# A change to a kernel

A Trainium2 kernel in raw Bass. Each change is traced through the code before it is run; then its result is given, and at the end why.

## The inputs

From the reference program:

~~~python
kernel_name = 'mk_macaron_d1_jaxref_r8_a0e4fb'
~~~

The reference program's inputs, by name, type and shape:

~~~text
L0_attn_x: float32 [8, 512, 128]
L0_attn_wq: float32 [128, 128]
L0_attn_bq: float32 [128]
L0_attn_wk: float32 [128, 128]
L0_attn_bk: float32 [128]
L0_attn_wv: float32 [128, 128]
L0_attn_bv: float32 [128]
L0_attn_wo: float32 [128, 128]
L0_attn_bo: float32 [128]
L0_ffn_W_r: float32 [128, 128]
L0_ffn_W_k: float32 [128, 128]
L0_ffn_W_v: float32 [128, 128]
L0_ffn_mu_r: float32 [128]
L0_ffn_mu_k: float32 [128]
~~~

## The kernel

This version passes the check below. Lines that stand in the diff are not repeated here, as marked.

~~~python
import numpy as np
import concourse.bass as bass
# ... lines 3 to 10 stand in the diff
def macaron_block(nc: bass.Bass, x: bass.AP, weights: bass.AP, columns: bass.AP, rows: bass.AP, out: bass.AP):
    fp32 = mybir.dt.float32
    bf16 = mybir.dt.bfloat16
    ALU = mybir.AluOpType
    ACT = mybir.ActivationFunctionType
    B, S, D = x.shape
    P = 128
    T = S // P
    DH = D // HEADS
    assert D == P and S == 512
    UNITS = 3 * B
    MV = nc.vector.BN_AGGR_DIM
    def ffn(u):
        return 0 <= u < B or 2 * B <= u < UNITS
    def att(u):
        return B <= u < 2 * B
    def layers(u):
# ... lines 28 to 33 stand in the diff
            return ctx.enter_context(nc.sbuf_tensor(name, shape, dt))
        def sem(name):
            return ctx.enter_context(nc.semaphore(name))
# ... lines 37 to 44 stand in the diff
        ones = sb("ones", [P, 1])
# ... lines 46 to 62 stand in the diff
        kact = ring("kact", 2, [P, S])
        gate = ring("gate", 2, [P, T, D])
        gated = ring("gated", 2, [P, T, D])
        ek = ring("ek", 2, [P, T, D])
        rk = ring("rk", 2, [P, T, D])
        kf = ring("kf", 2, [P, T, D])
        eq = ring("eq", 2, [P, S])
# ... lines 70 to 76 stand in the diff
        den = ring("den", 2, [P, T, HEADS])
        z = ring("z", 2, [P, T, HEADS])
        z_wide = ring("z_wide", 2, [P, T, HEADS, DH])
        qzT = ring("qzT", 2, [P, S])
        bank = [ctx.enter_context(nc.psum_tensor(f"bank{i}", [P, 512], fp32)) for i in range(8)]
        bank_T = bank[0:2]
        bank_K, bank_R, bank_V = bank[2:4], bank[4:6], bank[6:8]
        bank_k, bank_q, bank_d, bank_z, bank_g, bank_o = bank[2:8]
        x_loaded = [sem(f"x_loaded{c}") for c in range(B)]
        consts_loaded = sem("consts_loaded")
        id_made = sem("id_made")
        masks_made = sem("masks_made")
        pool_step = sem("pool_step")
        bias_ready = sem("bias_ready")
        bias_step = sem("bias_step")
        setup_done = sem("setup_done")
        stats_done = sem("stats_done")
        mean_var_ready = sem("mean_var_ready")
        var_eps_done = sem("var_eps_done")
        rstd_ready = sem("rstd_ready")
# ... lines 97 to 103 stand in the diff
        r_ready = sem("r_ready")
        kpos_done = sem("kpos_done")
        kact_ready = sem("kact_ready")
        gate_ready = sem("gate_ready")
        v_ready = sem("v_ready")
        gated_ready = sem("gated_ready")
        x_gated = sem("x_gated")
        ak_ready = sem("ak_ready")
        aq_ready = sem("aq_ready")
        ek_ready = sem("ek_ready")
        eq_ready = sem("eq_ready")
        kf_ready = sem("kf_ready")
        qf_ready = sem("qf_ready")
        gram_ps_ready = sem("gram_ps_ready")
        ksum_ps_ready = sem("ksum_ps_ready")
        gram_ready = sem("gram_ready")
        ksum_ready = sem("ksum_ready")
        kvT_ps_ready = sem("kvT_ps_ready")
        kvT_ready = sem("kvT_ready")
        den_ps_ready = sem("den_ps_ready")
        den_done = sem("den_done")
        z_ready = sem("z_ready")
        z_wide_ready = sem("z_wide_ready")
        zT_ready = sem("zT_ready")
        kvo_ps_ready = sem("kvo_ps_ready")
        kvo_ready = sem("kvo_ready")
        qz_ready = sem("qz_ready")
        o_ready = sem("o_ready")
        x_attended = sem("x_attended")
        stored = sem("stored")
        N_CONST = 3
        STEPS = range(-4, UNITS + 1)
        block = ctx.enter_context(nc.Block())
        def tiles(ap):
            return ap.rearrange("(t p) d -> p t d", p=P)
        @block.sync
        def _(sp):
            for c in range(B):
                sp.dma_start(X[:, c], tiles(x[c])).then_inc(x_loaded[c], 16)
            for c in range(B):
                sp.wait_ge(x_gated, B + c + 1)
                sp.dma_start(tiles(out[c]), X[:, c]).then_inc(stored, 16)
            sp.wait_ge(stored, 16 * B)
        @block.gpsimd
        def _(pool):
            nc.gpsimd.memset(ident[:], 0.0).then_inc(pool_step, 1)
            nc.gpsimd.memset(minus_half[:], -0.5).then_inc(pool_step, 1)
            pool.wait_ge(pool_step, 2)
            nc.gpsimd.affine_select(out=ident[:], in_=ident[:], compare_op=ALU.not_equal, fill=1.0, base=0,
                                    pattern=[[-1, P]], channel_multiplier=1).then_inc(id_made, 1)
# ... lines 154 to 170 stand in the diff
            def masks():
                nc.gpsimd.memset(head_mask[:], 1.0).then_inc(pool_step, 1)
                nc.gpsimd.memset(head_of[:], 1.0).then_inc(pool_step, 1)
                pool.wait_ge(pool_step, 4)
                for lo in range(2):
                    base, sign = ((0, 1), (DH - 1, -1))[lo]
                    nc.gpsimd.affine_select(out=head_mask[:], in_=head_mask[:], compare_op=ALU.is_ge, fill=0.0,
                                            base=base, pattern=[[-sign * DH, HEADS], [0, DH]],
                                            channel_multiplier=sign).then_inc(masks_made, 1)
                    nc.gpsimd.affine_select(out=head_of[:], in_=head_of[:], compare_op=ALU.is_ge, fill=0.0,
# ... lines 181 to 211 stand in the diff
                if n > 2:
                    act.wait_ge(kact_ready, n - 2)
                nc.scalar.activation(kpos[u % 2][:], bank_K[u % 2][:], ACT.Relu).then_inc(kpos_done, 1)
            def square_k(u):
                n = layers(u)
                act.wait_ge(kpos_done, n)
                if n > 2:
                    act.wait_ge(v_ready, n - 2)
                nc.scalar.activation(kact[u % 2][:], kpos[u % 2][:], ACT.Square).then_inc(kact_ready, 1)
            def gate_of(u):
                n = layers(u)
                act.wait_ge(r_ready, n)
                if n > 2:
                    act.wait_ge(gated_ready, n - 2)
                nc.scalar.activation(gate[u % 2][:].rearrange("p t d -> p (t d)"), bank_R[u % 2][:], ACT.Tanh,
                                     scale=0.5).then_inc(gate_ready, 1)
            def features_k(u):
                n = atts(u)
                act.wait_ge(ak_ready, n)
                if n > 2:
                    act.wait_ge(kf_ready, n - 2)
                flat = [r[u % 2][:].rearrange("p t d -> p (t d)") for r in (ek, rk)]
                nc.scalar.activation(flat[0], bank_k[:], ACT.Exp)
                nc.scalar.activation(flat[1], bank_k[:], ACT.Relu).then_inc(ek_ready, 1)
            def features_q(u):
                n = atts(u)
                act.wait_ge(aq_ready, n)
                if n > 2:
                    act.wait_ge(qf_ready, n - 2)
                nc.scalar.activation(eq[u % 2][:], bank_q[:], ACT.Exp, bias=COL[:, BQ:BQ + 1])
                nc.scalar.activation(rq[u % 2][:], bank_q[:], ACT.Relu, bias=COL[:, BQ:BQ + 1]).then_inc(eq_ready, 1)
            def widen_z(u):
                n = atts(u)
                act.wait_ge(z_ready, n)
                if n > 2:
                    act.wait_ge(zT_ready, n - 2)
                nc.scalar.activation(z_wide[u % 2][:].rearrange("p t h e -> p (t h) e"),
                                     z[u % 2][:].rearrange("p t h -> p (t h)").unsqueeze(2).to_broadcast([P, T * HEADS, DH]),
                                     ACT.Copy).then_inc(z_wide_ready, 1)
            def take_gram(u):
# ... lines 252 to 286 stand in the diff
                r, c = u % 4, u % B
                if u < B:
                    dve.wait_ge(x_loaded[c], 16)
                elif u < 2 * B:
                    dve.wait_ge(x_gated, c + 1)
# ... lines 292 to 298 stand in the diff
                dve.wait_ge(stats_done, u + 1)
                for t in range(T):
                    last = nc.vector.bn_aggr(mean_var[r][:, t, :], stats[r][:, t, :])
                last.then_inc(mean_var_ready, 1)
            def normalize(u):
                r, c = u % 4, u % B
                dve.wait_ge(rstd_ready, u + 1)
                if u >= 4:
                    dve.wait_ge(t_ready, u - 3)
# ... lines 308 to 328 stand in the diff
                dve.wait_ge(gate_ready, n)
                if n > 2:
                    dve.wait_ge(x_gated, n - 2)
                nc.vector.scalar_tensor_tensor(out=gated[u % 2][:].rearrange("p t d -> p (t d)"),
                                               in0=gate[u % 2][:].rearrange("p t d -> p (t d)"), scalar=1.0,
                                               in1=bank_V[u % 2][:], op0=ALU.add, op1=ALU.mult).then_inc(gated_ready, 1)
            def features_k(u):
# ... lines 336 to 342 stand in the diff
                n = atts(u)
                dve.wait_ge(eq_ready, n)
                nc.vector.scalar_tensor_tensor(out=qfT[u % 2][:], in0=eq[u % 2][:], scalar=1.0, in1=rq[u % 2][:],
                                               op0=ALU.min, op1=ALU.add).then_inc(qf_ready, 1)
# ... lines 347 to 357 stand in the diff
                nc.vector.tensor_tensor(kvT[u % 2][:], bank_g[:, 0:D], head_mask[:].rearrange("p h e -> p (h e)"),
                                        ALU.mult).then_inc(kvT_ready, 1)
            def z_of(u):
                n = atts(u)
                dve.wait_ge(den_ps_ready, n)
                nc.vector.tensor_scalar(den[u % 2][:].rearrange("p t h -> p (t h)"), bank_d[:, 64:64 + T * HEADS],
                                        DEN_EPS, None, ALU.add).then_inc(den_done, 1)
                dve.wait_ge(den_done, n)
                nc.vector.reciprocal(z[u % 2][:], den[u % 2][:]).then_inc(z_ready, 1)
            def scale_q(u):
                n = atts(u)
                dve.wait_ge(zT_ready, n)
                nc.vector.tensor_tensor(qzT[u % 2][:], qfT[u % 2][:], bank_z[:], ALU.mult).then_inc(qz_ready, 1)
# ... lines 371 to 428 stand in the diff
            def ffn_k(u):
                n = layers(u)
                pe.wait_ge(xk_ready, n)
                if n > 2:
                    pe.wait_ge(kpos_done, n - 2)
                if u == 2 * B:
                    pe.wait_ge(ek_ready, B)
                if u == 2 * B + 1:
                    pe.wait_ge(eq_ready, B)
                nc.tensor.matmul(bank_K[u % 2][:], W[:, W_K, :], xkT[u % 2][:], start=True, stop=True).then_inc(k_ready, 1)
            def ffn_r(u):
                n = layers(u)
                pe.wait_ge(xr_ready, n)
                if n > 2:
                    pe.wait_ge(gate_ready, n - 2)
                if u == 2 * B:
                    pe.wait_ge(den_done, B)
                if u == 2 * B + 1:
                    pe.wait_ge(qz_ready, B)
                for t in range(T):
                    last = nc.tensor.matmul(bank_R[u % 2][:, t * P:(t + 1) * P], xrT[u % 2][:, t * P:(t + 1) * P],
                                            W[:, W_R, :], start=True, stop=True)
                last.then_inc(r_ready, 1)
            def ffn_v(u):
                n = layers(u)
                pe.wait_ge(kact_ready, n)
                if n > 2:
# ... lines 456 to 461 stand in the diff
                    last = nc.tensor.matmul(bank_V[u % 2][:, t * P:(t + 1) * P], kact[u % 2][:, t * P:(t + 1) * P],
                                            Wv4[:], start=True, stop=True)
# ... lines 464 to 485 stand in the diff
                if n == 1:
                    pe.wait_ge(gated_ready, B)
                    pe.wait_ge(gate_ready, B)
                if n > 1:
                    pe.wait_ge(kvo_ready, n - 1)
                for t in range(T):
# ... lines 492 to 512 stand in the diff
                last.then_inc(den_ps_ready, 1)
            def att_z(u):
                n = atts(u)
                pe.wait_ge(z_wide_ready, n)
                if n > 1:
                    pe.wait_ge(qz_ready, n - 1)
                for t in range(T):
                    last = nc.tensor.transpose(bank_z[:, t * P:(t + 1) * P],
                                               z_wide[u % 2][:, t].rearrange("p h e -> p (h e)"), ident[:])
                last.then_inc(zT_ready, 1)
            def att_kvo(u):
                n = atts(u)
                pe.wait_ge(kvT_ready, n)
                nc.tensor.matmul(bank_g[:, 0:D], kvT[u % 2][:], W[:, WO, :], start=True, stop=True).then_inc(kvo_ps_ready, 1)
            def att_out(u):
                n = atts(u)
                pe.wait_ge(kvo_ready, n)
# ... lines 530 to 556 stand in the diff
                    ffn_v(s)
# ... lines 558 to 563 stand in the diff
    from concourse.bass_utils import run_bass_kernel_spmd as run
    given = {k: np.ascontiguousarray(v) for k, v in inputs.items()}
    arrays = {
# ... lines 567 to 574 stand in the diff
    args = [nc.dram_tensor(k, v.shape, mybir.dt.from_np(v.dtype), kind="ExternalInput").ap() for k, v in arrays.items()]
    out = nc.dram_tensor("out", arrays["x"].shape, mybir.dt.float32, kind="ExternalOutput").ap()
    macaron_block(nc, *args, out)
    r = run(nc, [arrays], core_ids=[0])
    return r.results[0]["out"]
~~~

## The check

Each version is built for the chip and then run in the instruction-level simulator with its race detector on. The run must end, and the outputs must be finite and agree with the reference within bounds. A version can fail by a data race, a semaphore race, a deadlock, NaN or inf, wrong values, a read of memory that it has not written, or a refusal by the build. The simulator fills memory that was never written with NaN and refuses most reads of bytes that still belong to an earlier tile.

## Change 1, to the kernel above

~~~diff
--- before.py
+++ after.py
@@ -3,8 +3,8 @@
 from concourse import mybir
 from contextlib import ExitStack
 W_R, W_K, W_V, WQ, WK, WV, WO = range(7)
-MU_R, MU_K, BQ = range(3)
-BK, BV, BO = range(3)
+MU_R, MU_K, BQ, BV = range(4)
+BK, BO = range(2)
 HEADS = 16
 LN_EPS = 1e-5
 DEN_EPS = 1e-6
@@ -28,6 +28,8 @@
         return u + 1 if u < B else B if u < 2 * B else u + 1 - B
     def atts(u):
         return min(max(u + 1 - B, 0), B)
+    def act_tiles(u):
+        return range(1, T) if att(u) else range(2, T)
     ctx = ExitStack()
     with ctx:
         def sb(name, shape, dt=fp32):
@@ -37,8 +39,11 @@
         X = sb("X", [P, B, T, D])
         W = sb("W", [P, 7, D])
         Wv4 = sb("Wv4", [P, D])
-        COL = sb("COL", [P, 3])
-        ROW = sb("ROW", [P, 3, D])
+        COL = sb("COL", [P, 4])
+        ROW = sb("ROW", [P, 2, D])
+        prev_mu = sb("prev_mu", [P, 2])
+        bv_heads = sb("bv_heads", [P, D])
+        bv_wo = sb("bv_wo", [P, D])
         ident = sb("ident", [P, P])
         head_mask = sb("head_mask", [P, HEADS, DH])
         head_of = sb("head_of", [P, HEADS])
@@ -46,17 +51,17 @@
         minus_half = sb("minus_half", [P, T])
         third = sb("third", [P, P], bf16)
         bias_k = sb("bias_k", [P, T, D], bf16)
-        bias_o = sb("bias_o", [P, T, D], bf16)
-        part = [[sb(f"part{i}{n}", [P, D], bf16 if n < 2 else fp32) for n in range(4)] for i in range(2)]
+        part = [sb(f"part{n}", [P, D], bf16 if n < 2 else fp32) for n in range(4)]
         def ring(name, n, shape):
             return [sb(f"{name}{i}", shape) for i in range(n)]
         stats = ring("stats", 4, [P, T, nc.vector.BN_STATS_DIM])
         mean_var = ring("mean_var", 4, [P, T, MV])
         var_eps = ring("var_eps", 4, [P, T])
         rstd = ring("rstd", 4, [P, T])
+        neg_mean = ring("neg_mean", 4, [P, T])
+        shift = ring("shift", 4, [P, T])
         xn = ring("xn", 4, [P, T, D])
-        xnT = ring("xnT", 3, [P, 1 + S])
-        diff = ring("diff", 2, [P, S])
+        xnT = ring("xnT", 3, [P, S])
         xkT = ring("xkT", 2, [P, S])
         xrT = ring("xrT", 2, [P, S])
         kpos = ring("kpos", 2, [P, S])
@@ -70,7 +75,9 @@
         rq = ring("rq", 2, [P, S])
         qfT = ring("qfT", 2, [P, S])
         gram = ring("gram", 2, [P, D])
-        ksum_diag = ring("ksum_diag", 2, [P, D])
+        kf2 = ring("kf2", 2, [P, T // 2, D])
+        kf1 = ring("kf1", 2, [P, D])
+        ksum = ring("ksum", 2, [P, 1])
         ksum_head = ring("ksum_head", 2, [P, HEADS])
         kvT = ring("kvT", 2, [P, D])
         kvo = ring("kvo", 2, [P, D])
@@ -97,7 +104,14 @@
         xn_ready = sem("xn_ready")
         t_ready = sem("t_ready")
         xnT_ready = sem("xnT_ready")
-        diff_ready = sem("diff_ready")
+        mu_x_ready = sem("mu_x_ready")
+        shift_ready = sem("shift_ready")
+        xn_act_ready = sem("xn_act_ready")
+        bo_added = sem("bo_added")
+        kf2_done = sem("kf2_done")
+        kf1_ready = sem("kf1_ready")
+        bv_wo_ps_ready = sem("bv_wo_ps_ready")
+        bv_wo_ready = sem("bv_wo_ready")
         xk_ready = sem("xk_ready")
         xr_ready = sem("xr_ready")
         k_ready = sem("k_ready")
@@ -154,17 +168,30 @@
             def rstd_of(u):
                 r = u % 4
                 pool.wait_ge(mean_var_ready, u + 1)
+                if u >= 4:
+                    pool.wait_ge(xn_act_ready, u - 3)
                 nc.gpsimd.tensor_scalar(var_eps[r][:], mean_var[r][:, :, 1], 1.0, LN_EPS, ALU.mult,
                                         ALU.add).then_inc(var_eps_done, 1)
+                nc.gpsimd.tensor_scalar(neg_mean[r][:], mean_var[r][:, :, 0], -1.0, 0.0, ALU.mult, ALU.add)
                 pool.wait_ge(var_eps_done, u + 1)
                 nc.gpsimd.tensor_tensor(rstd[r][:], var_eps[r][:], minus_half[:], ALU.pow).then_inc(rstd_ready, 1)
-            def difference(u):
-                n = layers(u)
-                pool.wait_ge(xnT_ready, u + 1)
-                if n > 2:
-                    pool.wait_ge(xr_ready, n - 2)
-                nc.gpsimd.tensor_tensor(diff[u % 2][:], xnT[u % 3][:, 1:1 + S], xnT[u % 3][:, 0:S],
-                                        ALU.subtract).then_inc(diff_ready, 1)
+                pool.wait_ge(rstd_ready, u + 1)
+                nc.gpsimd.tensor_tensor(shift[r][:], neg_mean[r][:], rstd[r][:], ALU.mult).then_inc(shift_ready, 1)
+            def add_bo(u):
+                pool.wait_ge(xn_ready, u + 1)
+                pool.wait_ge(xn_act_ready, u + 1)
+                bo = ROW[:, BO, :].unsqueeze(1).to_broadcast([P, T, D])
+                nc.gpsimd.tensor_tensor(X[:, u % B], X[:, u % B], bo, ALU.add).then_inc(bo_added, 1)
+            def sum_kf(u):
+                n = atts(u)
+                k = kf[u % 2]
+                pool.wait_ge(kf_ready, n)
+                if n > 2:
+                    pool.wait_ge(ksum_ps_ready, n - 2)
+                nc.gpsimd.tensor_tensor(kf2[u % 2][:], k[:, 0:T // 2, :], k[:, T // 2:T, :], ALU.add).then_inc(kf2_done, 1)
+                pool.wait_ge(kf2_done, n)
+                nc.gpsimd.tensor_tensor(kf1[u % 2][:], kf2[u % 2][:, 0, :], kf2[u % 2][:, 1, :],
+                                        ALU.add).then_inc(kf1_ready, 1)
             def add_gated(u):
                 pool.wait_ge(gated_ready, layers(u))
                 nc.gpsimd.tensor_tensor(X[:, u % B], X[:, u % B], gated[u % 2][:], ALU.add).then_inc(x_gated, 1)
@@ -181,31 +208,47 @@
                                             base=base, pattern=[[-sign * DH, HEADS]],
                                             channel_multiplier=sign).then_inc(masks_made, 1)
                     pool.wait_ge(masks_made, 2 * lo + 2)
+            masks()
             for s in STEPS:
+                if att(s - 1):
+                    sum_kf(s - 1)
+                if ffn(s - 1):
+                    add_gated(s - 1)
                 if 0 <= s + 4 < UNITS:
                     rstd_of(s + 4)
                 if s == 0:
-                    masks()
-                if ffn(s + 2):
-                    difference(s + 2)
-                if ffn(s):
-                    add_gated(s)
+                    pool.wait_ge(consts_loaded, 16 * N_CONST)
+                if att(s + 2):
+                    add_bo(s + 2)
         @block.scalar
         def _(act):
             act.dma_start(COL[:], columns).then_inc(consts_loaded, 16)
             act.dma_start(W[:], weights.rearrange("(i p) d -> p i d", p=P)).then_inc(consts_loaded, 16)
             act.dma_start(ROW[:], rows.partition_broadcast(P)).then_inc(consts_loaded, 16)
+            def normalize(u):
+                r, c = u % 4, u % B
+                act.wait_ge(shift_ready, u + 1)
+                if u >= 4:
+                    act.wait_ge(t_ready, u - 3)
+                    if att(u - 4):
+                        act.wait_ge(gram_ps_ready, atts(u - 4))
+                for t in act_tiles(u):
+                    last = nc.scalar.activation(xn[r][:, t, :], X[:, c, t, :], ACT.Identity,
+                                                bias=shift[r][:, t:t + 1], scale=rstd[r][:, t:t + 1])
+                last.then_inc(xn_act_ready, 1)
             def take_xnT(u):
                 act.wait_ge(t_ready, u + 1)
-                if u == 0:
-                    act.wait_ge(setup_done, 1)
-                if u >= 3:
-                    v = u - 3
-                    if ffn(v):
-                        act.wait_ge(xr_ready, layers(v))
-                    else:
-                        act.wait_ge(aq_ready, atts(v))
-                nc.scalar.activation(xnT[u % 3][:, 1:1 + S], bank_T[u % 2][:], ACT.Copy).then_inc(xnT_ready, 1)
+                if att(u):
+                    if atts(u) > 3:
+                        act.wait_ge(aq_ready, atts(u) - 3)
+                    nc.scalar.activation(xnT[u % 3][:], bank_T[u % 2][:], ACT.Copy).then_inc(xnT_ready, 1)
+                else:
+                    if layers(u) > 2:
+                        act.wait_ge(k_ready, layers(u) - 2)
+                        act.wait_ge(r_ready, layers(u) - 2)
+                    nc.scalar.activation(xkT[u % 2][:], bank_T[u % 2][:], ACT.Copy, scale=COL[:, MU_K:MU_K + 1])
+                    nc.scalar.activation(xrT[u % 2][:], bank_T[u % 2][:], ACT.Copy,
+                                         scale=COL[:, MU_R:MU_R + 1]).then_inc(mu_x_ready, 1)
             def relu_k(u):
                 n = layers(u)
                 act.wait_ge(k_ready, n)
@@ -252,35 +295,26 @@
                 n = atts(u)
                 act.wait_ge(gram_ps_ready, n)
                 nc.scalar.activation(gram[u % 2][:], bank_g[:, 0:D], ACT.Copy).then_inc(gram_ready, 1)
-            def take_kvo(u):
-                n = atts(u)
-                act.wait_ge(kvo_ps_ready, n)
-                if n > 2:
-                    act.wait_ge(o_ready, n - 2)
-                nc.scalar.activation(kvo[u % 2][:], bank_g[:, 0:D], ACT.Copy).then_inc(kvo_ready, 1)
             for s in STEPS:
+                if s == -2:
+                    act.wait_ge(consts_loaded, 16 * N_CONST)
                 if ffn(s):
-                    if s == 0:
-                        act.wait_ge(consts_loaded, 16 * N_CONST)
                     relu_k(s)
                     square_k(s)
                     gate_of(s)
                 if att(s):
                     features_k(s)
-                if att(s - 1):
-                    widen_z(s - 1)
-                if att(s):
                     features_q(s)
-                if att(s - 1):
-                    take_kvo(s - 1)
                 if 0 <= s + 2 < UNITS:
                     take_xnT(s + 2)
                 if att(s):
                     take_gram(s)
+                if att(s - 1):
+                    widen_z(s - 1)
+                if 0 <= s + 3 < UNITS:
+                    normalize(s + 3)
         @block.vector
         def _(dve):
-            for r in range(3):
-                nc.vector.memset(xnT[r][:, 0:1], 0.0)
             nc.vector.memset(ones[:], 1.0)
             nc.vector.memset(third[:], 1.0 / 32).then_inc(setup_done, 1)
             def stats_of(u):
@@ -292,7 +326,7 @@
                 else:
                     dve.wait_ge(x_attended, c + 1)
                 if u >= 4:
-                    dve.wait_ge(rstd_ready, u - 3)
+                    dve.wait_ge(shift_ready, u - 3)
                 for t in range(T):
                     last = nc.vector.bn_stats(stats[r][:, t, :], X[:, c, t, :])
                 last.then_inc(stats_done, 1)
@@ -308,21 +342,19 @@
                     if att(u - 4):
                         dve.wait_ge(gram_ps_ready, atts(u - 4))
                 for t in range(T):
+                    if t in act_tiles(u):
+                        continue
                     last = nc.vector.tensor_scalar(xn[r][:, t, :], X[:, c, t, :], mean_var[r][:, t, 0:1],
                                                    rstd[r][:, t:t + 1], ALU.subtract, ALU.mult)
                 last.then_inc(xn_ready, 1)
             def mix(u):
                 n = layers(u)
-                prev = xnT[u % 3][:, 0:S]
-                dve.wait_ge(diff_ready, n)
-                if n > 2:
-                    dve.wait_ge(k_ready, n - 2)
-                nc.vector.scalar_tensor_tensor(out=xkT[u % 2][:], in0=diff[u % 2][:], scalar=COL[:, MU_K:MU_K + 1],
-                                               in1=prev, op0=ALU.mult, op1=ALU.add).then_inc(xk_ready, 1)
-                if n > 2:
-                    dve.wait_ge(r_ready, n - 2)
-                nc.vector.scalar_tensor_tensor(out=xrT[u % 2][:], in0=diff[u % 2][:], scalar=COL[:, MU_R:MU_R + 1],
-                                               in1=prev, op0=ALU.mult, op1=ALU.add).then_inc(xr_ready, 1)
+                dve.wait_ge(mu_x_ready, n)
+                prev = bank_T[u % 2][:, 0:S - 1]
+                for mixed, m, ready in ((xkT, MU_K, xk_ready), (xrT, MU_R, xr_ready)):
+                    rest = mixed[u % 2][:, 1:S]
+                    nc.vector.scalar_tensor_tensor(out=rest, in0=prev, scalar=prev_mu[:, m:m + 1], in1=rest,
+                                                   op0=ALU.mult, op1=ALU.add).then_inc(ready, 1)
             def gate_values(u):
                 n = layers(u)
                 dve.wait_ge(v_ready, n)
@@ -336,7 +368,8 @@
                 n = atts(u)
                 dve.wait_ge(ek_ready, n)
                 if n > 2:
-                    dve.wait_ge(ksum_ps_ready, n - 2)
+                    dve.wait_ge(gram_ps_ready, n - 2)
+                    dve.wait_ge(kf2_done, n - 2)
                 nc.vector.scalar_tensor_tensor(out=kf[u % 2][:], in0=ek[u % 2][:], scalar=1.0, in1=rk[u % 2][:],
                                                op0=ALU.min, op1=ALU.add).then_inc(kf_ready, 1)
             def features_q(u):
@@ -347,11 +380,15 @@
             def spread_ksum(u):
                 n = atts(u)
                 dve.wait_ge(ksum_ps_ready, n)
-                if n == 1:
-                    dve.wait_ge(masks_made, 4)
-                nc.vector.tensor_scalar(ksum_diag[u % 2][:], ident[:], bank_d[:, 0:1], None, ALU.mult)
+                nc.vector.tensor_copy(ksum[u % 2][:], bank_d[:, 0:1])
                 nc.vector.tensor_scalar(ksum_head[u % 2][:], head_of[:], bank_d[:, 0:1], None,
                                         ALU.mult).then_inc(ksum_ready, 1)
+            def take_kvo(u):
+                n = atts(u)
+                dve.wait_ge(kvo_ps_ready, n)
+                dve.wait_ge(ksum_ready, n)
+                nc.vector.scalar_tensor_tensor(out=kvo[u % 2][:], in0=bv_wo[:], scalar=ksum[u % 2][:], in1=bank_g[:, 0:D],
+                                               op0=ALU.mult, op1=ALU.add).then_inc(kvo_ready, 1)
             def mask_kv(u):
                 n = atts(u)
                 dve.wait_ge(kvT_ps_ready, n)
@@ -371,58 +408,72 @@
             def add_attended(u):
                 n = atts(u)
                 dve.wait_ge(o_ready, n)
+                dve.wait_ge(bo_added, n)
                 xc = X[:, u % B].rearrange("p t d -> p (t d)")
                 nc.vector.tensor_tensor(xc, xc, bank_o[:], ALU.add).then_inc(x_attended, 1)
-            def split_bias(i, row, bias):
-                a, b, rest, rest2 = part[i]
-                k = 3 * i
-                R = ROW[:, row, :]
+            def split_bk():
+                a, b, rest, rest2 = part
+                R = ROW[:, BK, :]
                 nc.vector.tensor_copy(a[:], R).then_inc(bias_step, 1)
-                dve.wait_ge(bias_step, k + 1)
+                dve.wait_ge(bias_step, 1)
                 nc.vector.tensor_tensor(rest[:], R, a[:], ALU.subtract).then_inc(bias_step, 1)
-                dve.wait_ge(bias_step, k + 2)
+                dve.wait_ge(bias_step, 2)
                 nc.vector.tensor_copy(b[:], rest[:]).then_inc(bias_step, 1)
-                dve.wait_ge(bias_step, k + 3)
-                nc.vector.tensor_tensor(rest2[:], rest[:], b[:], ALU.subtract).then_inc(bias_ready, 1)
-                dve.wait_ge(bias_ready, 2 * i + 1)
+                dve.wait_ge(bias_step, 3)
+                nc.vector.tensor_tensor(rest2[:], rest[:], b[:], ALU.subtract).then_inc(bias_step, 1)
+                dve.wait_ge(bias_step, 4)
                 for q, p in enumerate((a, b, rest2)):
                     rows32 = slice(32 * q, 32 * q + 32)
-                    nc.vector.tensor_copy(bias[rows32], p[rows32].unsqueeze(1).to_broadcast([32, T, D]))
-                nc.vector.memset(bias[96:128], 0.0).then_inc(bias_ready, 1)
+                    nc.vector.tensor_copy(bias_k[rows32], p[rows32].unsqueeze(1).to_broadcast([32, T, D]))
+                nc.vector.memset(bias_k[96:128], 0.0).then_inc(bias_ready, 1)
             for s in STEPS:
-                if att(s - 1):
-                    mask_kv(s - 1)
-                    z_of(s - 1)
                 if s == -2:
                     dve.wait_ge(consts_loaded, 16 * N_CONST)
+                    nc.vector.tensor_scalar(prev_mu[:], COL[:, 0:2], -1.0, 1.0, ALU.mult, ALU.add)
                     nc.vector.tensor_scalar(Wv4[:], W[:, W_V, :], 0.25, None, ALU.mult).then_inc(setup_done, 1)
+                    dve.wait_ge(masks_made, 4)
+                    nc.vector.tensor_scalar(bv_heads[:], head_mask[:].rearrange("p h e -> p (h e)"), COL[:, BV:BV + 1],
+                                            None, ALU.mult).then_inc(setup_done, 1)
+                if s == -1:
+                    dve.wait_ge(setup_done, 3)
+                if s == 0:
+                    split_bk()
                 if s == 1:
-                    split_bias(0, BK, bias_k)
-                    split_bias(1, BO, bias_o)
+                    dve.wait_ge(bv_wo_ps_ready, 1)
+                    nc.vector.tensor_copy(bv_wo[:], bank[7][:, 0:D]).then_inc(bv_wo_ready, 1)
+                if att(s - 1):
+                    mask_kv(s - 1)
                 if ffn(s + 1):
                     mix(s + 1)
                 if att(s):
                     features_k(s)
+                if att(s - 1):
+                    spread_ksum(s - 1)
+                    take_kvo(s - 1)
                 if 0 <= s + 4 < UNITS:
                     stats_of(s + 4)
                 if att(s - 1):
-                    scale_q(s - 1)
+                    z_of(s - 1)
                 if att(s):
                     features_q(s)
+                if att(s - 1):
+                    scale_q(s - 1)
                 if 0 <= s + 3 < UNITS:
                     normalize(s + 3)
                 if ffn(s):
                     gate_values(s)
-                if att(s):
-                    spread_ksum(s)
                 if att(s - 1):
                     add_attended(s - 1)
         @block.tensor
         def _(pe):
             def transpose_x(u):
                 pe.wait_ge(xn_ready, u + 1)
+                pe.wait_ge(xn_act_ready, u + 1)
                 if u >= 2:
-                    pe.wait_ge(xnT_ready, u - 1)
+                    if ffn(u - 2):
+                        pe.wait_ge(xr_ready, layers(u - 2))
+                    else:
+                        pe.wait_ge(xnT_ready, atts(u - 2))
                 for t in range(T):
                     last = nc.tensor.transpose(bank_T[u % 2][:, t * P:(t + 1) * P], xn[u % 4][:, t, :], ident[:])
                 last.then_inc(t_ready, 1)
@@ -456,6 +507,8 @@
                     pe.wait_ge(gated_ready, n - 2)
                 if u == 2 * B:
                     pe.wait_ge(kvo_ready, B)
+                if u == 1:
+                    pe.wait_ge(bv_wo_ready, 1)
                 if u == 2 * B + 1:
                     pe.wait_ge(x_attended, B)
                 for t in range(T):
@@ -464,22 +517,22 @@
                 last.then_inc(v_ready, 1)
             def att_k(u):
                 n = atts(u)
-                pe.wait_ge(xnT_ready, u + 1)
+                pe.wait_ge(xnT_ready, n)
                 if n == 1:
-                    pe.wait_ge(bias_ready, 4)
+                    pe.wait_ge(bias_ready, 1)
                     pe.wait_ge(kpos_done, B)
                 if n > 1:
                     pe.wait_ge(ek_ready, n - 1)
                 nc.tensor.matmul(bank_k[:], third[:], bias_k[:].rearrange("p t d -> p (t d)"), start=True, stop=False)
                 for t in range(T):
-                    last = nc.tensor.matmul(bank_k[:, t * P:(t + 1) * P], xnT[u % 3][:, 1 + t * P:1 + (t + 1) * P],
+                    last = nc.tensor.matmul(bank_k[:, t * P:(t + 1) * P], xnT[u % 3][:, t * P:(t + 1) * P],
                                             W[:, WK, :], start=False, stop=(t == T - 1))
                 last.then_inc(ak_ready, 1)
             def att_q(u):
                 n = atts(u)
                 if n > 1:
                     pe.wait_ge(eq_ready, n - 1)
-                nc.tensor.matmul(bank_q[:], W[:, WQ, :], xnT[u % 3][:, 1:1 + S], start=True, stop=True).then_inc(aq_ready, 1)
+                nc.tensor.matmul(bank_q[:], W[:, WQ, :], xnT[u % 3][:], start=True, stop=True).then_inc(aq_ready, 1)
             def att_gram(u):
                 n = atts(u)
                 pe.wait_ge(kf_ready, n)
@@ -492,21 +545,20 @@
                     last = nc.tensor.matmul(bank_g[:, 0:D], xn[u % 4][:, t, :], kf[u % 2][:, t, :],
                                             start=(t == 0), stop=(t == T - 1))
                 last.then_inc(gram_ps_ready, 1)
+            def att_ksum(u):
+                n = atts(u)
+                pe.wait_ge(kf1_ready, n)
                 if n > 1:
                     pe.wait_ge(den_done, n - 1)
-                for t in range(T):
-                    last = nc.tensor.matmul(bank_d[:, 0:1], kf[u % 2][:, t, :], ones[:], start=(t == 0), stop=(t == T - 1))
-                last.then_inc(ksum_ps_ready, 1)
+                nc.tensor.matmul(bank_d[:, 0:1], kf1[u % 2][:], ones[:], start=True, stop=True).then_inc(ksum_ps_ready, 1)
             def att_kv(u):
                 n = atts(u)
                 pe.wait_ge(gram_ready, n)
+                nc.tensor.matmul(bank_g[:, 0:D], W[:, WV, :], gram[u % 2][:], start=True, stop=True).then_inc(kvT_ps_ready, 1)
+            def att_den(u):
+                n = atts(u)
+                pe.wait_ge(qf_ready, n)
                 pe.wait_ge(ksum_ready, n)
-                nc.tensor.matmul(bank_g[:, 0:D], W[:, WV, :], gram[u % 2][:], start=True, stop=False)
-                nc.tensor.matmul(bank_g[:, 0:D], ROW[:, BV, :], ksum_diag[u % 2][:], start=False,
-                                 stop=True).then_inc(kvT_ps_ready, 1)
-            def att_den(u):
-                n = atts(u)
-                pe.wait_ge(qf_ready, n)
                 for t in range(T):
                     last = nc.tensor.matmul(bank_d[:, 64 + t * HEADS:64 + (t + 1) * HEADS],
                                             qfT[u % 2][:, t * P:(t + 1) * P], ksum_head[u % 2][:], start=True, stop=True)
@@ -530,27 +582,29 @@
                 pe.wait_ge(qz_ready, n)
                 if n > 1:
                     pe.wait_ge(x_attended, n - 1)
-                nc.tensor.matmul(bank_o[:], third[:], bias_o[:].rearrange("p t d -> p (t d)"), start=True, stop=False)
                 for t in range(T):
                     last = nc.tensor.matmul(bank_o[:, t * P:(t + 1) * P], qzT[u % 2][:, t * P:(t + 1) * P],
-                                            kvo[u % 2][:], start=False, stop=(t == T - 1))
+                                            kvo[u % 2][:], start=True, stop=True)
                 last.then_inc(o_ready, 1)
             pe.wait_ge(id_made, 1)
             for s in STEPS:
                 if s == 0:
-                    pe.wait_ge(setup_done, 2)
+                    pe.wait_ge(setup_done, 3)
+                    nc.tensor.matmul(bank[7][:, 0:D], bv_heads[:], W[:, WO, :], start=True, stop=True).then_inc(bv_wo_ps_ready, 1)
                 if att(s - 1):
                     att_kv(s - 1)
-                    att_den(s - 1)
                 if ffn(s):
                     ffn_k(s)
                     ffn_r(s)
                 if att(s):
                     att_k(s)
+                if att(s - 1):
+                    att_ksum(s - 1)
+                    att_kvo(s - 1)
+                if att(s):
                     att_q(s)
                 if att(s - 1):
-                    att_z(s - 1)
-                    att_kvo(s - 1)
+                    att_den(s - 1)
                 if 0 <= s + 2 < UNITS:
                     transpose_x(s + 2)
                 if ffn(s):
@@ -558,6 +612,7 @@
                 if att(s):
                     att_gram(s)
                 if att(s - 1):
+                    att_z(s - 1)
                     att_out(s - 1)
 def kernel(**inputs):
     import concourse.bacc as bacc
@@ -567,8 +622,9 @@
         "x": given["L0_attn_x"],
         "weights": np.concatenate([given[f"L0_ffn_{n}"].T for n in ("W_r", "W_k", "W_v")]
                                   + [given[f"L0_attn_{n}"] for n in ("wq", "wk", "wv", "wo")], axis=0),
-        "columns": np.stack([given["L0_ffn_mu_r"], given["L0_ffn_mu_k"], given["L0_attn_bq"]], axis=1),
-        "rows": np.stack([given["L0_attn_bk"], given["L0_attn_bv"], given["L0_attn_bo"]], axis=0),
+        "columns": np.stack([given["L0_ffn_mu_r"], given["L0_ffn_mu_k"], given["L0_attn_bq"], given["L0_attn_bv"]],
+                            axis=1),
+        "rows": np.stack([given["L0_attn_bk"], given["L0_attn_bo"]], axis=0),
     }
     arrays = {k: np.ascontiguousarray(v) for k, v in arrays.items()}
     nc = bacc.Bacc("TRN2", target_bir_lowering=False, num_devices=1)
~~~

### Trace

1. Hunks in diff order.
   - Index constants: BV moves from ROW to COL. `act_tiles` gives ACT tiles 1..3 for att units and 2..3 otherwise.
   - SBUF: COL [P,4], ROW [P,2,D], new prev_mu, bv_heads, bv_wo; bias_o, diff, ksum_diag removed; new neg_mean, shift, kf2, kf1, ksum; xnT loses its zero column.
   - Semaphores: diff_ready replaced by mu_x_ready, shift_ready, xn_act_ready, bo_added, kf2_done, kf1_ready, bv_wo_ps_ready, bv_wo_ready.
   - Pool: neg_mean and shift in `rstd_of`; `difference` removed; `add_bo`, `sum_kf` added; `masks()` moved first; `add_gated` one step later.
   - ACT: half of normalize; `take_xnT` writes xkT/xrT scaled from bank_T for ffn; `take_kvo` leaves; loop reordered.
   - DVE: in-place `mix` from bank_T, `take_kvo`, `ksum`, bv_heads, bv_wo, `split_bk`; loop reordered.
   - PE: `transpose_x` waits, `att_ksum` split from `att_gram`, bias matmuls dropped, bv_heads matmul into bank[7], `att_den`, `att_kvo`, `att_z` moved.
   - Host: columns and rows restacked.

2. Arithmetic of the host and bias change. columns are mu_r, mu_k, bq, bv, matching 0..3; rows are bk, bo, matching 0..1. bv_heads[p,j] = mask[p,j]·bv[p], so `bank[7][:, 0:D]` holds, for each j, the sum over p in head(j) of bv[p]·WO[p,d]. `take_kvo` adds ksum[j] times that, which equals the old masked ksum·bv term multiplied by WO. The `bo` term is added to X by Pool. The algebra agrees.

3. `mix`: column 0 gets mu·x from ACT and nothing more; columns 1..511 get mu·x[t] + (1−mu)·x[t−1], with prev = `bank_T[u % 2][:, 0:S - 1]`. Equal to prev + mu·(x−prev) with a zero predecessor. prev_mu is written at s=-2, and `dve.wait_ge(setup_done, 3)` at s=-1 precedes mix(0); third, Wv4, bv_heads supply the 3. Values are right.

4. Is bank_T shared unsafely by ACT, DVE and PE? DVE waits mu_x_ready, raised by the second ACT copy; ACT is strict FIFO, so both reads are over. PE waits `xr_ready, layers(u - 2)` before rewriting the bank; for att, xnT_ready. The bank has one user at a time.

5. Does Pool's shift read an unwritten neg_mean? `pool.wait_ge(rstd_ready, u + 1)` sits on an instruction issued after neg_mean, and each Q7 core runs in FIFO order, so completion on all cores covers it. Reuse of slot r waits xn_act_ready u−3, and DVE's `stats_of` waits shift_ready u−3 before new mean_var.

6. Is X raced by `add_bo`? It waits xn_ready and xn_act_ready u+1, both readers of X[c]; `add_attended` waits bo_added n. ROW is covered by consts_loaded 48 at s=0. Closed.

7. `take_kvo` lost `act.wait_ge(o_ready, n - 2)`. It is now on DVE, at step u+1, after `add_attended(u-2)` at step u−1, which waited o_ready n−2. ksum and ksum_head are likewise behind z_of(u−2), which waited den_done and den_ps_ready.

8. kf rings: `features_k` waits gram_ps_ready and kf2_done n−2, the two readers of kf; kf1 waits ksum_ps_ready n−2. bank[7] at s=0: DVE copies it at s=1 and `ffn_v(1)` waits bv_wo_ready 1 before writing bank_V[1]. Ordered.

9. A middle att step on PE, s with both att(s) and att(s−1): att_kv(s−1), att_k(s), att_ksum(s−1), att_kvo(s−1), att_q(s), att_den(s−1), transposes, att_gram(s), att_z(s−1), att_out(s−1). att_ksum needs kf1_ready (Pool step s, from kf_ready of DVE step s−1) and den_done n−1 (DVE step s−1). att_kvo needs kvT_ready, from mask_kv early in DVE's step. att_den needs ksum_ready, from spread_ksum, before which DVE needs only ek_ready(s) and ksum_ps_ready. Each source stands earlier on its queue, so middle steps advance.

10. The last att trip is step s = 2B, where att(2B−1) and ffn(2B) both hold. PE's new order is
   `att_kv(s - 1)`, then `ffn_k(s)`, `ffn_r(s)`, then `att_ksum(s - 1)`, `att_kvo(s - 1)`, `att_den(s - 1)`.
   Before the change att_den(s−1) stood ahead of ffn_k and ffn_r. Does either ffn call depend on what moved behind it?

11. `ffn_k(2B)` waits xk_ready, kpos_done and `pe.wait_ge(ek_ready, B)`. The last ek comes from ACT's step 2B−1, so it proceeds. `ffn_r(2B)`, in no hunk, still has
   `if u == 2 * B: pe.wait_ge(den_done, B)`, guarding bank 4, which is bank_R[0] and bank_d alike.

12. Who raises den_done to B? Only `z_of`, once per att unit: `.then_inc(den_done, 1)`. n = atts(2B−1) = min(B, B) = B, so the B-th increment is z_of(2B−1). That call begins `dve.wait_ge(den_ps_ready, n)`. den_ps_ready reaches B only through att_den(2B−1), in `if att(s - 1): att_den(s - 1)` at step 2B, behind ffn_r(2B) on the same PE stream. At the wait den_done is at most B−1.

13. Could another party release it? DVE stops even earlier: spread_ksum(2B−1) waits ksum_ps_ready B, from att_ksum(2B−1), also behind ffn_r. PE's pull-ahead of LDWEIGHTS does not carry later matmuls past a semaphore wait in its stream; matmuls run in program order. The cycle is PE ffn_r(2B) → den_done B → DVE z_of(2B−1) → den_ps_ready B → PE att_den(2B−1) → ffn_r(2B). It holds for every schedule and every B.

14. Remaining places: `ffn_v(2B)` waits kvo_ready B and comes after att_kvo, so that one alone would be fine; the qz_ready and x_attended waits of 2B+1 refer to step 2B work. `ACT.Copy` with a column scale: an ACTIVATE accepts per-partition pointer scales, as the Trainium skill's ScalarE page says; nothing printed shows a refusal. SBUF growth is small.

15. Weighing: no data race, wrong value or unwritten read was established in the steps before 2B. The block at `pe.wait_ge(den_done, B)` is certain, because its only producer's prerequisite was moved behind it on the same queue. The forecast is a hang at the first unit of the second ffn, with PE in ffn_r and DVE in spread_ksum.

Verdict before the run: it deadlocks (chance of passing: 2 in 100).

### Result

The version deadlocked.

~~~text
DeadlockException: Deadlock detected!
simulate(): machine quiescent with 23 timeline(s) still parked — deadlock:
  Core 0: DVE waits for PE, PE waits for DVE.
  Core 0: DVE is stuck at I-1361 (TensorCopy, kernel.py:383): ksum_ps_ready (Sem147) is 7 and must be >= 8. PE I-2049 (Matmult, kernel.py:553) would add 1, but comes 5 instructions after I-2043, where PE is stuck.
  Core 0: PE is stuck at I-2043 (Matmult, kernel.py:500): den_done (Sem153) is 7 and must be >= 8. DVE I-1378 (TensorScalarPtr, kernel.py:400) would add 1, but comes 13 instructions after I-1361, where DVE is stuck.
  Core 0: SP is stuck at I-61 (DMACopy, kernel.py:159): x_gated (Sem139) is 8 and must be >= 9. PL I-338 (TensorTensor, kernel.py:197) would add 1, but comes 5 instructions after I-330, where PL is stuck; 7 more instructions would add to it.
  Core 0: ACT is stuck at I-705 (EventSemaphore, just before kernel.
~~~

## Trying a fix

Steps 12 and 13 found it, with B = 8: PE, in `ffn_r(2B)`, sees den_done 7 and needs 8; DVE, in `spread_ksum(2B-1)`, sees ksum_ps_ready 7 and needs 8. `ffn_r` has to follow `att_ksum` and `att_den` on PE.

~~~diff
--- before.py
+++ after.py
@@ -596,5 +596,4 @@
                 if ffn(s):
                     ffn_k(s)
-                    ffn_r(s)
                 if att(s):
                     att_k(s)
@@ -606,4 +605,6 @@
                 if att(s - 1):
                     att_den(s - 1)
+                if ffn(s):
+                    ffn_r(s)
                 if 0 <= s + 2 < UNITS:
                     transpose_x(s + 2)
~~~

At step 2B PE now issues `att_ksum`, `att_kvo` and `att_den` before `ffn_r`, and none of their producers needs r_ready 9. DVE can reach `z_of` and raise den_done to 8. ACT may park in `gate_of` meanwhile, but its `take_gram(2B-1)` stands earlier. `ffn_v` and `att_z` still follow `ffn_r`; other steps keep their order. The bank guards stay. The remaining risk is a race or wrong value in the second ffn that the hang hid. Chance of passing: 86 in 100.

The patched version passed the check.

The run confirms that the hang is gone, and the check found no race or wrong value behind it; the patched version was not run on a chip. The patch cures the fault: `den_done` and its guard of bank 4 stay. It gives up only the place of `ffn_r(2B)` ahead of `att_ksum`, `att_kvo` and `att_den` on PE. Every other step keeps its order, and the printed code shows no other place to mend.

## Why change 1 failed

The rule comes from the code: an engine runs its stream in order, so a wait must not precede, on its own engine, the work its producer needs.

The wait also stood in the passing kernel. There `att_den(s - 1)` preceded `ffn_r(s)`, and the ksum matmul sat in `att_gram`, a step earlier.

A chip would hang too: the cycle is in the program's own semaphore waits, which the Trainium skill's page on hangs names as a cause (not run).

The trace in hindsight. The forecast was right by the right cause; steps 10 to 13 decided it.

Step 6 is false in "both readers of X[c]": `bn_stats` in `stats_of` is a third reader, covered because `xn_ready` follows it.

Step 9 is false in "DVE needs only ek_ready(s) and ksum_ps_ready": before `spread_ksum` DVE also waits `kvT_ps_ready` n in `mask_kv`, `gram_ps_ready` and `kf2_done` n-2 in `features_k`, and, at step 2B-1, `mu_x_ready` in `mix(2B)`. Each is raised by work that does not wait for `spread_ksum` of that step, so middle steps still advance.

Step 14 is false in "SBUF growth is small": the buffers removed (`diff`, `ksum_diag`, `bias_o`, one set of `part`, a row of `ROW`) outweigh those added, by about 4 KB per partition, so SBUF use shrinks; the verdict does not rest on it.

No verdict rested on left-out lines. The failing version was built and simulated as far as step 2B with `ACT.Copy` and a column scale, so neither refuses it. The patched version ran to the end and passed, which bears out the view that the block at step 2B was the one fault that the check could find.

To carry over. When calls are reordered on one engine's stream, recheck the waits on that stream, those that stayed in place included: trace each awaited increment back to see whether it now needs an instruction later on the same stream. Steps where two phases overlap, and the waits that hand a bank from one to the other, are easy to miss.
